# A change to a kernel

A Trainium2 kernel in raw Bass. Each change is traced through the code before it is run; then its result is given, and at the end why.

## The inputs

The reference program's inputs, by name, type and shape:

~~~text
x: float32 [2048, 512]
adj: float32 [2048, 2048]
L0_gnn_adj_scaling_factor: float32 []
L0_gnn_weight: float32 [512, 512]
L0_gnn_wgt_alpha: float32 []
L0_gnn_act_alpha: float32 []
L0_gnn_act_alpha2: float32 []
L1_gnn_W1: float32 [512, 64]
L1_gnn_W2: float32 [64, 64]
L1_gnn_W3: float32 [512, 64]
L1_gnn_U1_0: float32 [512, 512]
L1_gnn_U1_1: float32 [512, 512]
L1_gnn_U2_0: float32 [512, 512]
L1_gnn_U2_1: float32 [512, 512]
L1_gnn_gamma: float32 [512]
L1_gnn_beta: float32 [512]
~~~

## The kernel

This version passes the check below. Parts that the changes do not touch are left out, as marked.

~~~python
import numpy as np
import concourse.bass as bass
from concourse import mybir
from contextlib import ExitStack
F32, F16, I32 = mybir.dt.float32, mybir.dt.float16, mybir.dt.int32
ALU, ACT, AX = mybir.AluOpType, mybir.ActivationFunctionType, mybir.AxisListType
P = 128
N, D, DA = 2048, 512, 64
T = N // P
KC = D // P
G = 4
NG = T // G
CH = 512
NC = N // CH
ROUND = 12582912.0
# ... lines 16 to 43 left out
R_FIRST = 9
R_LATE = 4
R_BEHIND = ((0, 1, 1, 1), (1, 3, 4, 3))
# ... lines 47 to 50 left out
def diffusion(s, g):
    first = R_FIRST + sum(R_BEHIND[s][:g]) + s * (T - R_LATE)
    return [divmod(first + j, T) for j in range(R_BEHIND[s][g])]
# ... lines 54 to 61 left out
class Chain:
    def __init__(self, eng, sem, base=0):
        self.eng, self.sem, self.base, self.n = eng, sem, base, 0
    def __call__(self, ins, behind=0):
        self.n += 1
        ins.then_inc(self.sem, 1)
        self.eng.wait_ge(self.sem, self.base + self.n - behind)
    def free(self, ins):
        self.n += 1
        ins.then_inc(self.sem, 1)
def build(nc, x, adjT, scal, w, W1T, W2, W3, U10, U11, U20, U21, gamma, beta, out):
    ctx = ExitStack()
    with ctx:
# ... lines 75 to 92 left out
        E = sb("E", [P, 2 * G, N], F32)
# ... lines 94 to 97 left out
        AT, ET = turns[:, 0, :, :, :], turns[:, 1, :, :, :]
# ... lines 99 to 121 left out
        sc = sb("sc", [P, 32], F32)
# ... lines 123 to 156 left out
        wq = E[:, 7, 0:N // 2].bitcast(F16).rearrange("p (k d) -> p k d", k=KC)
# ... lines 158 to 160 left out
        w_raw = ET[:, :, :, :].rearrange("p h t c -> p (h t c)").bitcast(F32).rearrange("p (k d) -> p k d", k=KC)
# ... lines 162 to 167 left out
        (s_const, s_ident, s_scal, s_win, s_uin, s_wsmall, s_gb, s_vmean, s_wstat, s_wvar, s_lnvar, s_quantw, s_wscale,
         s_uscaled, s_upart_h, s_upart_l, s_lnpow, s_xq, s_xqT, s_xqTc, s_mm1, s_mm1r, s_sup, s_w12, s_wpk) = [sem(n) for n in (
            "s_const", "s_ident", "s_scal", "s_win", "s_uin", "s_wsmall", "s_gb", "s_vmean", "s_wstat", "s_wvar", "s_lnvar",
            "s_quantw", "s_wscale", "s_uscaled", "s_upart_h", "s_upart_l", "s_lnpow", "s_xq", "s_xqT", "s_xqTc",
            "s_mm1", "s_mm1r", "s_sup", "s_w12", "s_wpk")]
# ... lines 173 to 195 left out
        c_dve, c_act = sem("c_dve"), sem("c_act")
# ... lines 197 to 230 left out
        def _(sp):
            sp.dma_start(w_raw, weights_src(w)).then_inc(s_win, 16)
            sp.dma_start(sc[:, 0:4], scal.partition_broadcast(P)).then_inc(s_scal, 16)
# ... lines 234 to 333 left out
            def r_span(rs, a, b):
# ... lines 335 to 337 left out
                else:
                    with sp.Fori(a, b, 2) as t:
# ... lines 340 to 376 left out
            def pairs(s, g):
                last = s == 1 and g == NG - 1
                if last:
# ... lines 380 to 385 left out
                for i in range(G):
# ... lines 387 to 394 left out
                    if last and i == 1:
# ... lines 396 to 398 left out
                    if last and i == 2:
# ... lines 400 to 427 left out
        def _(pool):
# ... lines 429 to 438 left out
            for m, v in ((ident, 1.0), (id_sw, SW), (ident32, 1.0), (minus, -1.0), (minus_e, -1.0 / SE)):
                q.affine_select(out=m[:, :], in_=m[:, :], compare_op=ALU.not_equal, fill=v, base=0,
# ... lines 441 to 447 left out
            q.tensor_tensor(sc[:, 11:12], sc[:, 10:11], powc[:, 0, 0:1], ALU.pow).then_inc(s_wscale, 1)
# ... lines 449 to 457 left out
            def u_lo(n):
                pool.wait_ge(s_upart_h, n + 1)
                q.tensor_tensor(u_parts[n][:, :, 1, :], u_raw, u_parts[n][:, :, 0, :],
                                ALU.subtract).then_inc(s_upart_l, 1)
# ... lines 462 to 466 left out
            def x_lo(n, halves):
                pool.wait_ge(s_xf, n + 1)
                pool.wait_ge(s_xh, n + 1)
                q.tensor_tensor(halves[:, 1, :], XF[:, :], halves[:, 0, :], ALU.subtract).then_inc(s_xl, 1)
            def pk_lo(n, s, t, before, count):
# ... lines 472 to 474 left out
                q.tensor_tensor(Plz[0:DA, i], PKf[0:DA, :], Phh[0:DA, i], ALU.subtract).then_inc(s_pklo, 1)
                pool.wait_ge(s_pklo, 2 * n + 1 + OPEN)
                q.tensor_tensor(Khl[DA:P, s, i], PKf[DA:P, :], Khl[DA:P, s, i], ALU.subtract).then_inc(s_pklo, 1)
                pool.wait_ge(s_pklo, 2 * n + 2 + OPEN)
            def v_lo(m, halves=VHL):
                pool.wait_ge(s_vh, m + 1)
                q.tensor_tensor(halves[:, 1, :], RT[:, :], halves[:, 0, :], ALU.subtract).then_inc(s_vl, 1)
            def of(halves, t):
                return halves[:, bass.ds(t, 1), :, :].rearrange("p o h d -> p (o h) d")
            def l0(t):
                pool.wait_ge(s_var, t + 1)
                q.tensor_tensor(sc[:, 14:15], sc[:, 13:14], powc[:, 0, 0:1], ALU.pow).then_inc(s_pow, 1)
# ... lines 487 to 496 left out
            with pool.Fori(2, T) as t:
# ... lines 498 to 509 left out
            def r_span(rs, a, b):
                with pool.Fori(a, b) as t:
                    r_sum(rs, t, a >= T - R_LATE)
            def post(t, last=False):
                if last:
# ... lines 515 to 517 left out
                q.tensor_tensor(XHL[:, 1, :], WF[:, :], XHL[:, 0, :], ALU.subtract).then_inc(s_wl, 1)
                if not last:
# ... lines 520 to 545 left out
        def _(pe):
            mm, tr = nc.tensor.matmul, nc.tensor.transpose
            pe.wait_ge(s_ident, 10)
            pe.wait_ge(s_const, 4)
            pe.wait_ge(s_vmean, 1)
            mm(LB[0][:, 0:2], mean_w[:, :], sc[:, 5:7], start=True, stop=True).then_inc(s_wstat, 1)
            pe.wait_ge(s_wsmall, 48)
            for k in range(KC):
                i = mm(LB[1][:, k * DA:(k + 1) * DA], w1t[:, k * P:(k + 1) * P], w2s, start=True, stop=True)
            i.then_inc(s_w12, 1)
            pe.wait_ge(s_quantw, 1)
            banks = (AB, RB)
            def xq_transposed(b, i):
                t = b * G + i
                pe.wait_ge(s_xq, b + 1)
                pe.wait_ge(s_xqTc, max(t - 1, 0) + OPEN)
                for k in range(KC):
                    ins = tr(TB[i % 2][:, :].bitcast(F16)[:, k * P:(k + 1) * P], xq[b % 2][:, i, k * P:(k + 1) * P], ident[:, :])
                ins.then_inc(s_xqT, 1)
            def xq_product(b, i):
                t = b * G + i
                pe.wait_ge(s_xqTc, t + 1 + OPEN)
                pe.wait_ge(s_mm1r, max(t - 1, 0) + OPEN)
                for k in range(KC):
                    ins = mm(banks[i % 2][:, :], XT[:, i % 2, k, :], wq[:, k, :], start=(k == 0), stop=(k == KC - 1))
                ins.then_inc(s_mm1, 1)
            for b in range(NG):
                xq_transposed(b, 0)
                for i in range(1, G):
                    xq_transposed(b, i)
                    xq_product(b, i - 1)
                xq_product(b, G - 1)
            def adj_product_hi(t, h):
                pe.wait_ge(s_ah, t + 1)
                pe.wait_ge(s_x1, t)
                for j in range(T):
                    mm(AB[:, :], turns[:, h, 0, j, :], sup[:, j, :], start=(j == 0), stop=False)
            def adj_product_lo(t, h, n=None):
                pe.wait_ge(s_al, t + 1)
                for j in range(T):
                    if j == T // 4 and n is not None:
                        x_halves_turned(n)
                    mm(AB[:, :], turns[:, h, 1, j, :], sup[:, j, :], start=False, stop=(j == T - 1))
                pe.wait_ge(s_part, t + 1)
                mm(LB[0][:, 0:1], key_sums[:, h, :], powc[:, 1, 0:1], start=True, stop=True).then_inc(s_mm2, 1)
            def three(dst, hi, lo, whi, wlo, first=True, last=True):
                n = 0
                for a, b in ((hi, whi), (lo, whi), (hi, wlo)):
                    for k in range(KC):
                        i = mm(dst, a(k), b(k), start=(first and n == 0), stop=(last and n == 3 * KC - 1))
                        n += 1
                return i
            xh, xl = (lambda k: XT[:, 0, k, :]), (lambda k: XT[:, 1, k, :])
            def turned(bank, src):
                for k in range(KC):
                    i = mm(bank[:, k * P:(k + 1) * P], src(k), ident32[:, :], is_transpose=True,
                           start=(k == 0), stop=(k == KC - 1), skip_group_check=True)
                return i
            def less(bank, hi, unit):
                return mm(bank[:, :], unit[:, :], hi, start=False, stop=True, skip_group_check=True)
            def x_halves_turned(n):
                pe.wait_ge(s_pkc, n + OPEN)
                pe.wait_ge(s_xh, n + 1)
                pe.wait_ge(s_xl, n + 1 + OPEN)
                for h in range(2):
                    for k in range(KC):
                        c = h * KC + k
                        i = tr(XB[:, :].bitcast(F16)[:, c * P:(c + 1) * P],
                               XR[:, bass.ds(n, 1), h, k * P:(k + 1) * P].rearrange("p o d -> p (o d)"), ident[:, :])
                i.then_inc(s_xT, 1)
            def x_turned(n):
                pe.wait_ge(s_pkc, T + OPEN)
                pe.wait_ge(s_wf, n - T + OPEN)
                pe.wait_ge(s_xf, n + 1)
                turned(XB, lambda k: XF[:, k * P:(k + 1) * P]).then_inc(s_xT, 1)
            def x_rest(n):
                pe.wait_ge(s_xTh, n - T + 1)
                less(XB, XT[:, 0, :, :].rearrange("p k c -> p (k c)"), minus).then_inc(s_xTs, 1)
            def pk_product(n, bank):
                three(bank[:, 0:P], lambda k: WPK[:, k, 0, :], lambda k: WPK[:, k, 1, :], xh, xl).then_inc(s_pk, 1)
            def post0(n):
                pe.wait_ge(s_xTc, n + 1)
                pe.wait_ge(s_ue, n + OPEN)
# ... lines 629 to 634 stand in the diff
                pk_product(n, XB)
                pe.wait_ge(s_ue, n + OPEN)
                three(UB[:, :], xh, xl, lambda k: U10p[:, k, 0, :], lambda k: U10p[:, k, 1, :]).then_inc(s_u, 1)
                pe.wait_ge(s_ve, n + OPEN)
                three(RB[:, :], xh, xl, lambda k: U11p[:, k, 0, :], lambda k: U11p[:, k, 1, :]).then_inc(s_v, 1)
            pe.wait_ge(s_sup, NG)
            adj_product_hi(0, 0)
# ... lines 642 to 648 stand in the diff
                post0(t - 1)
            with pe.Fori(1, T - 1, 2) as odd:
                layer0(odd, 1)
                layer0(odd + 1, 0)
            layer0(T - 1, 1)
            x_halves_turned(T - 1)
            post0_last(T - 1)
            def logits_chunk(s, gq, t, c):
                m = NC * (t + s * T) + c
                if gq or isinstance(t, int):
                    pe.wait_ge(s_lc, m - 1 + OPEN)
                elif c >= 2:
                    pe.wait_ge(s_lc, NC * t + c - 1 + OPEN)
                else:
                    pe.wait_ge(s_lc, NC * t + OPEN)
                keys = Khl[:, s, c * CH:(c + 1) * CH]
                mm(LB[c % 2][:, :], Phh[:, bass.ts(t, P)], keys, start=True, stop=False)
                mm(LB[c % 2][:, :], Plz[:, bass.ts(t, P)], keys, start=False, stop=True).then_inc(s_lf, 1)
            def logits(s, g):
                pe.wait_ge(s_pklo, 2 * T * (s + 1) + OPEN)
                if s + g == 0:
                    pe.wait_ge(s_x1, T)
                if g == 0:
                    r = s * (T - R_LATE)
                    if s:
                        pe.wait_ge(s_xf, 2 * T)
                    for t in range(G):
                        for c in range(NC):
                            logits_chunk(s, s * NG, t, c)
                            n = 2 * (NC * t + c)
                            if s == 0 and n == R_HI - 2:
                                pe.wait_ge(s_vl, T + OPEN)
                            r_products(0, r, r % 2, (AB, RB)[r % 2], n, n + 2)
                    return
                with pe.Fori(g * G, g * G + G) as t:
                    for c in range(NC):
                        logits_chunk(s, s * NG + g, t, c)
            def r_products(rs, t, odd, bank, a, b):
                r = t + rs * T
                vs = XR if rs else VR
                if rs and isinstance(t, int) and t == 0 and a == 0:
                    pe.wait_ge(s_vr, 16)
                    pe.wait_ge(s_vl, 2 * T - 1 + OPEN)
                for k in range(a, b):
                    if rs and isinstance(t, int) and t == 0 and k == R_HI - 2:
                        pe.wait_ge(s_vl, 2 * T + OPEN)
                    if k == 0:
                        pe.wait_ge(s_atinh[odd], 8 * r - 8 * odd + 16)
                    if k == R_HI:
                        pe.wait_ge(s_atinl, 16 * r + 16)
                    j = k // 2 if k < R_HI else k - R_HI
                    if k < R_HI:
                        i = mm(bank[:, :], at_hi[odd][:, j, :], vs[:, j, k % 2, :], start=(k == 0), stop=False)
                    else:
                        i = mm(bank[:, :], AT[:, 1, j, :], vs[:, j, 0, :], start=False, stop=(k == R_ALL - 1))
                    if k == R_HI - 1:
                        i.then_inc(s_rh, 1)
                    if k == R_ALL - 1:
                        i.then_inc(s_r, 1)
            def bank_free(s, c):
                kind, t = BANK_USES[s][c - 2]
                if kind == "r":
                    pe.wait_ge(s_re, t + 1 + OPEN)
                elif s == 0:
                    pe.wait_ge(s_xf, t + T + 1)
                else:
                    pe.wait_ge(s_ue, t + 2 * T + 1 + OPEN)
            def r_one(rs, t):
                woven = rs == 0 and t in (0, T - R_LATE)
                if not woven:
                    pe.wait_ge(s_re, t - 1 + rs * T + OPEN)
                r_products(rs, t, t % 2, (AB, RB)[t % 2], R_HI if woven else 0, R_ALL)
            def r_span(rs, a, b):
                with pe.Fori(a, b, 2) as t:
                    if a != T - R_LATE + 1:
                        pe.wait_ge(s_re, t - 1 + rs * T + OPEN)
                    r_products(rs, t, 1, RB, 0, R_ALL)
                    pe.wait_ge(s_re, t + rs * T + OPEN)
                    r_products(rs, t + 1, 0, AB, 0, R_ALL)
            def e_turned(qq, slot, c):
# ... lines 729 to 747 left out
            def u_product(t):
# ... lines 749 to 754 left out
                three(UB[:, :], xh, xl, lambda k: UW[:, k, 0, :], lambda k: UW[:, k, 1, :], first=False).then_inc(s_u, 1)
# ... lines 756 to 850 left out
        def _(act):
# ... lines 852 to 862 left out
            def support_out(t):
                act.wait_ge(s_mm1, t + 1 + OPEN)
                a(to_round[:, t, :], (AB, RB)[t % 2][:, :], ACT.Copy, scale=sc[:, 22:23]).then_inc(s_mm1r, 1)
            def support_rounded(b):
                tiles = slice(G * b, G * b + G)
                act.wait_ge(s_lifted, b + 1)
                a(sup[:, tiles, :], to_round[:, tiles, :], ACT.Copy, bias=-ROUND).then_inc(s_sup, 1)
# ... lines 870 to 911 left out
            def post0(t, last=False):
                if last:
# ... lines 914 to 917 left out
                if not last:
# ... lines 919 to 924 left out
                if not last:
# ... lines 926 to 937 left out
            with act.Fori(2, T - 1) as t:
# ... lines 939 to 998 left out
            def r_span(rs, a, b):
                late = a >= T - R_LATE
                with act.Fori(a, b, 2) as t:
# ... lines 1002 to 1049 left out
                e_lo(qq, 2)
                e_hi(qq, 3)
                if post:
                    xT_hi(t - 1 + T)
                if ahead:
                    act.wait_ge(s_tf, NC * (qq + 1) + OPEN)
                    logits_out(qq + 2 * G, slot, (0, 1))
                e_lo(qq, 3)
                if more:
                    e_hi(qq + 1, 0)
                if post:
                    xT_lo(t - 1 + T)
                    post_out(t - 1)
                if more:
                    e_lo(qq + 1, 0)
                    e_hi(qq + 1, 1)
                if post:
                    w_out(t - 1)
                if ahead:
                    logits_out(qq + 2 * G, slot, (2, 3))
                    if s:
                        squared(qq + 2 * G, slot)
                a_out(s, g, t, slot, bank_of(s, g, R_BEHIND[s][g] + i))
                if more:
                    e_lo(qq + 1, 1)
                    e_hi(qq + 1, 2)
                if post:
                    pk(t - 1 + T, 1, t - 1, UB)
            def group_start(s, g):
                t, rows = G * g, diffusion(s, g)
                if s == 0 and g:
                    xT_hi(t - 1 + T)
                    xT_lo(t - 1 + T)
                    post_out(t - 1)
                    w_out(t - 1)
                    if g < NG - 1:
                        terms(s, g + 1, range(early(g + 1)))
                    pk(t - 1 + T, 1, t - 1, UB)
                for j, (rs, r) in enumerate(rows):
                    r_out(rs, r, bank_of(s, g, j), half=(j < len(rows) - 1))
                    if s and j == 0 and 0 < g < NG - 1:
                        terms(s, g + 1, range(early(g + 1)))
                e_hi(t + s * T, 0)
                e_hi(t + s * T, 1)
            def pairs(s, g):
                for i in range(G):
                    tile(s, g, i)
            def last_post():
                xT_hi(2 * T - 1)
                xT_lo(2 * T - 1)
                pk(2 * T - 1, 1, T - 1, UB)
                w_out(T - 1)
                post_out(T - 1)
            step_order(0, logits, terms, r_one, r_span, group_start, pairs, last_post)
            step_order(1, logits, terms, r_one, r_span, group_start, pairs, last_post)
        @block.vector
        def _(dve):
            v = nc.vector
            ch = Chain(dve, c_dve)
            dve.wait_ge(s_win, 16)
            for k in range(KC):
                i = v.bn_stats(st6[:, k, :], w_raw[:, k, :])
            ch(i)
            ch(v.bn_aggr(sc[:, 16:18], st6[:, :, :].rearrange("p a b -> p (a b)")))
            ch(v.tensor_tensor(sc[:, 6:7], sc[:, 16:17], sc[:, 16:17], ALU.mult))
            ch(v.tensor_tensor(sc[:, 6:7], sc[:, 6:7], sc[:, 17:18], ALU.add))
            dve.wait_ge(s_scal, 16)
            v.tensor_copy(sc[:, 5:6], sc[:, 16:17]).then_inc(s_vmean, 1)
            dve.wait_ge(s_wstat, 1)
            NW = D * D
            ch(v.tensor_copy(sc[:, 7:9], LB[0][:, 0:2]))
            ch(v.tensor_tensor(sc[:, 9:10], sc[:, 7:8], sc[:, 7:8], ALU.mult))
            ch(v.tensor_tensor(sc[:, 9:10], sc[:, 8:9], sc[:, 9:10], ALU.subtract))
            v.tensor_scalar(sc[:, 10:11], sc[:, 9:10], NW / (NW - 1.0), None, ALU.mult).then_inc(s_wvar, 1)
            ch(v.reciprocal(sc[:, 18:22], sc[:, 0:4]))
            ch(v.tensor_scalar(sc[:, 22:23], sc[:, 2:3], 1.0 / 15, None, ALU.mult))
            ch(v.tensor_scalar(sc[:, 23:24], sc[:, 1:2], 1.0 / 7, None, ALU.mult))
            ch(v.tensor_scalar(sc[:, 24:25], sc[:, 3:4], 1.0 / (15 * SA), sc[:, 0:1], ALU.mult, ALU.mult))
            ch(v.tensor_tensor(sc[:, 24:25], sc[:, 24:25], sc[:, 18:19], ALU.mult))
            dve.wait_ge(s_wscale, 1)
# ... lines 1130 to 1137 stand in the diff
                    (ch if i == G - 1 else ch.free)(v.bn_stats(st6[:, i, :], x_all[:, G * b + i, :]))
                for i in range(G):
                    (ch if i == G - 1 else ch.free)(v.bn_aggr(mv[:, G * b + i, :], st6[:, i, :]))
                tiles = slice(G * b, G * b + G)
                v.tensor_scalar(rstd[:, tiles], mv[:, tiles, 1], EPS, None, ALU.add).then_inc(s_lnvar, 1)
            ch.free(v.memset(pre[:, :, :, :], 0.0))
            ch.free(v.memset(ge[:, :, :], 0.0))
            ch(v.memset(flag[:, :], 0.0))
            def quantise_x(b):
                tiles = slice(G * b, G * b + G)
                dve.wait_ge(s_lnpow, b + 1)
                for i in range(G):
                    t = G * b + i
                    (ch if i == G - 1 else ch.free)(v.tensor_scalar(
                        to_round[:, t, :], x_all[:, t, :], mv[:, t, 0:1], rstd[:, t:t + 1], ALU.subtract, ALU.mult))
                u = to_round[:, tiles, :]
                ch(v.tensor_scalar(u, u, 0.0, sc[:, 20:21], ALU.max, ALU.mult))
                ch(v.tensor_scalar(u, u, 1.0, 15.0, ALU.min, ALU.mult))
                if b >= 2:
                    dve.wait_ge(s_xqT, G * (b - 1) + OPEN)
                else:
                    dve.wait_ge(s_quantw, 1)
                v.tensor_scalar(xq[b % 2], u, ROUND, ROUND, ALU.add, ALU.subtract).then_inc(s_xq, 1)
            def quantise_support(b):
                tiles = slice(G * b, G * b + G)
                dve.wait_ge(s_mm1r, G * (b + 1) + OPEN)
                u = to_round[:, tiles, :]
                ch(v.tensor_scalar(u, u, sc[:, 23:24], 0.0, ALU.mult, ALU.max))
                ch(v.tensor_scalar(u, u, sc[:, 21:22], 15.0, ALU.mult, ALU.mult))
                if b < NG - 1:
                    v.tensor_scalar(u, u, 15.0, ROUND, ALU.min, ALU.add).then_inc(s_lifted, 1)
                else:
                    ch(v.tensor_scalar(u, u, 15.0, ROUND, ALU.min, ALU.add))
                    v.tensor_scalar(sup[:, tiles, :], u, ROUND, None, ALU.subtract).then_inc(s_sup, 1)
            def wpk_parts(ct):
                dve.wait_ge(s_w12, 1)
                ct(v.tensor_scalar(AD[:, 0:KC * DA], LB[1][:, 0:KC * DA], SW, None, ALU.mult))
                ct(v.tensor_scalar(AD[:, KC * DA:2 * KC * DA], w3s.rearrange("p k d -> p (k d)"), SW, None, ALU.mult))
                for wi in range(2):
                    src = AD[:, wi * KC * DA:(wi + 1) * KC * DA].rearrange("p (k c) -> p k c", k=KC)
                    c = slice(wi * DA, (wi + 1) * DA)
                    v.tensor_copy(WPK[:, :, 0, c], src).then_inc(s_wpk, 1)
                    dve.wait_ge(s_wpk, 2 * wi + 1)
                    v.tensor_tensor(WPK[:, :, 1, c], src, WPK[:, :, 0, c], ALU.subtract).then_inc(s_wpk, 1)
            def adj_sums(t):
                dve.wait_ge(s_raw, 16 * t + 16)
                v.tensor_reduce(key_sums[:, t % 2, :], raw[:, t % 2, :].rearrange("p (j c) -> p c j", j=T), AX.X,
                                ALU.add).then_inc(s_part, 1)
            def adj_lo(t):
                dve.wait_ge(s_ah, t + 1)
                v.scalar_tensor_tensor(turns[:, t % 2, 1, :, :].rearrange("p t c -> p (t c)"), raw[:, t % 2, :], SA,
                                       turns[:, t % 2, 0, :, :].rearrange("p t c -> p (t c)"), ALU.mult,
# ... lines 1190 to 1204 stand in the diff
                dve.wait_ge(s_diag, t)
                ct(v.tensor_tensor(own, raw[:, t % 2, bass.ts(t, P)], ident32[:, :], ALU.add))
                dve.wait_ge(s_diagout, 16 * t)
# ... lines 1208 to 1218 stand in the diff
                ct(v.tensor_scalar(sc[:, 25:26], LB[0][:, 0:1], 2.0, 1.0, ALU.mult, ALU.add))
                ct(v.tensor_scalar(sc[:, 25:26], sc[:, 25:26], 1e-12, SA, ALU.max, ALU.mult))
                v.scalar_tensor_tensor(X1T, AB[:, :], sc[:, 24:25], x_all[:, t, :], ALU.mult, ALU.add).then_inc(s_x1, 1)
                dve.wait_ge(s_x1, t + 1)
                ct(v.bn_stats(st6[:, 0, :], X1T))
                ct.free(v.reciprocal(rinv[:, bass.ds(t, 1)], sc[:, 25:26]))
                ct(v.bn_aggr(mv[:, 0, :], st6[:, 0, :]))
                v.tensor_scalar(sc[:, 13:14], mv[:, 0, 1:2], EPS, None, ALU.add).then_inc(s_var, 1)
                dve.wait_ge(s_pow, t + 1)
# ... lines 1228 to 1237 stand in the diff
            layer0(T - 1, True)
            base -= 3
            base += per0 * T
            def row(k):
                return g4[:, k, :]
            def pair(k):
                return g4[:, k:k + 2, :]
            junk = [WS[:, :].bitcast(mybir.dt.bfloat16)[:, h * N:(h + 1) * N] for h in range(2)]
            def s_of(e, t, k, op):
                return v.scalar_tensor_tensor(junk[t % 2], e, g4[:, k, t:t + 1], e, op, ALU.mult,
                                              accum_out=g4[:, F_, t:t + 1])
            def both(k):
                return g4[:, k:k + 1, :].broadcast_to([P, 2, G])
            def bisect(e, t):
                c = slice(t, t + 1)
                lo, hi, u, f, tgt, a1, a2 = (g4[:, k, c] for k in (LO, HI, U, F_, TGT, A1, A2))
                v.memset(lo, E_LOW)
                v.memset(hi, E_TOP)
                v.drain()
                with dve.Fori(0, BISECT):
                    v.tensor_tensor(u, lo, hi, ALU.add)
                    v.drain()
                    v.tensor_scalar(u, u, 0.5, None, ALU.mult)
                    v.drain()
                    s_of(e, t, U, ALU.is_ge)
                    v.drain()
                    v.tensor_tensor(a1, f, tgt, ALU.is_ge)
                    v.drain()
                    v.tensor_tensor(a2, a1, u, ALU.mult)
                    v.scalar_tensor_tensor(u, a1, 2 * E_TOP, u, ALU.mult, ALU.add)
                    v.drain()
                    v.tensor_tensor(lo, lo, a2, ALU.max)
                    v.tensor_tensor(hi, hi, u, ALU.min)
                    v.drain()
                v.tensor_copy(g4[:, THR, c], lo)
                v.drain()
            def rank_equals(e, t):
                thr, rest, a2 = g4[:, THR, t:t + 1], g4[:, A1, t:t + 1], g4[:, A2, t:t + 1]
                s_of(e, t, THR, ALU.is_gt)
                v.reciprocal(a2, thr)
                v.drain()
                v.tensor_tensor(rest, g4[:, TGT, t:t + 1], g4[:, F_, t:t + 1], ALU.subtract)
                v.drain()
                v.tensor_tensor(rest, rest, a2, ALU.mult)
                v.drain()
                v.tensor_scalar(rest, rest, 1.0, None, ALU.add)
                c16 = WS[:, :].bitcast(F16)
                cnt = [c16[:, 0:N], c16[:, N:2 * N]]
                v.tensor_scalar(cnt[0], e, thr, None, ALU.is_equal)
                v.drain()
                def running(bufs, k, size):
                    sh = 1
                    while sh < size:
                        a, b = bufs[k], bufs[1 - k]
                        v.tensor_tensor(b[:, :, sh:], a[:, :, sh:], a[:, :, :size - sh], ALU.add)
                        v.tensor_copy(b[:, :, :sh], a[:, :, :sh])
                        v.drain()
                        k, sh = 1 - k, 2 * sh
                    return k
                k = running([u.rearrange("p (b r) -> p b r", r=RUN) for u in cnt], 0, RUN)
                runs = cnt[k].rearrange("p (b r) -> p b r", r=RUN)
                free = [cnt[1 - k][:, h * (N // RUN):(h + 1) * (N // RUN)].unsqueeze(1) for h in range(2)]
                v.tensor_copy(free[0], runs[:, :, RUN - 1].unsqueeze(1))
                v.drain()
                before = free[running(free, 0, N // RUN)][:, 0, :N // RUN - 1]
                v.tensor_tensor(runs[:, 1:, :], runs[:, 1:, :], before.unsqueeze(2).broadcast_to([P, N // RUN - 1, RUN]),
                                ALU.add)
                v.drain()
                v.tensor_scalar(cnt[k], cnt[k], rest, None, ALU.is_ge)
                v.drain()
                v.scalar_tensor_tensor(cnt[k], e, thr, cnt[k], ALU.is_equal, ALU.mult)
                v.drain()
                v.scalar_tensor_tensor(e, cnt[k], 1.0, e, ALU.is_lt, ALU.mult)
                v.drain()
            def slots_of(g):
                first = (g % 2) * G
                return [(first + t, t) for t in range(G)], bass.ds(first, G)
            def largest(g, gq, ct, part):
                for slot, t in slots_of(g)[0][part]:
                    dve.wait_ge(s_lc, NC * G * gq + NC * (t + 1) + OPEN)
# ... lines 1318 to 1327 left out
            def first_guess(g, gq, ct):
                tiles, sl = slots_of(g)
                def moments():
# ... lines 1331 to 1338 left out
                    ct(v.scalar_tensor_tensor(row(VAR), row(MSQ), 1.0 / N, row(A1), ALU.mult, ALU.subtract))
# ... lines 1340 to 1352 left out
            def search(g, gq, ct):
# ... lines 1354 to 1356 left out
                if s == 0:
# ... lines 1358 to 1361 left out
                    ct.free(v.tensor_tensor(row(LNU), row(LNU), row(MEAN), ALU.subtract))
# ... lines 1363 to 1366 left out
                for it in range(SEARCH_N):
# ... lines 1368 to 1379 left out
                    ct(v.tensor_tensor(row(D_), row(F_), row(TGT), ALU.subtract))
                    ct.free(v.copy_predicated(pair(HI), gi2[:, 0:2, :], pair(U)))
                    ct(v.copy_predicated(pair(LO), gi2[:, 2:4, :], pair(U)))
                    if it == 0:
# ... lines 1384 to 1389 left out
                        ct(v.scalar_tensor_tensor(row(A1), row(A1), 0.0, row(A2), ALU.min, ALU.subtract))
                        ct(v.scalar_tensor_tensor(row(A1), row(A1), -1.0, row(U), ALU.mult, ALU.mult))
                        ct(v.tensor_tensor(row(U), row(A1), row(B0), ALU.min))
                    elif it < SEARCH_N - 1:
                        ct(v.tensor_tensor(g4[:, DU:WD + 1, :], g4[:, U:DHI + 1, :], g4[:, UP:DLO + 1, :], ALU.subtract))
# ... lines 1395 to 1399 left out
                        ct(v.tensor_tensor(pair(S0), g4[:, U:LO + 1:LO - U, :], pair(S0), ALU.subtract))
# ... lines 1401 to 1419 left out
            def settle(g, gq, ct):
# ... lines 1421 to 1432 left out
                for slot, t in tiles:
                    ct(v.tensor_scalar(WS[:, :], E[:, slot, :], g4[:, HI, t:t + 1], None, ALU.subtract))
# ... lines 1435 to 1448 left out
                ct.free(v.tensor_tensor(h8[:, :, :], pre[:, 0, :, 9:], many(THR), ALU.subtract))
# ... lines 1450 to 1507 left out
            start = base
            for s in range(2):
                SEARCH_N = SEARCH[s]
                for g in range(NG):
                    ct = Chain(dve, c_dve, start)
# ... lines 1513 to 1529 left out
            ch = Chain(dve, c_dve, start)
            dve.wait_ge(s_gb, 32)
            for b, (t0, t1) in enumerate(FIN):
# ... lines 1533 to 1537 left out
                ch.free(v.tensor_tensor(x1, x1, wide(bet), ALU.add))
# ... lines 1539 to 1544 left out
                for t in range(k):
                    ch(v.bn_stats(st6[:, t, :], y[:, t, :]))
                for t in range(k):
                    ch(v.bn_aggr(mv[:, t0 + t, :], st6[:, t, :]))
                v.tensor_scalar(frs[:, t0:t1], mv[:, t0:t1, 1], EPS * SV * SV, None, ALU.add).then_inc(s_fvar, 1)
                dve.wait_ge(s_frs, b + 1)
                for t in range(k):
                    m = t0 + t
                    ch.free(v.tensor_scalar(y[:, t, :], y[:, t, :], mv[:, m, 0:1], frs[:, m:m + 1],
                                            ALU.subtract, ALU.mult))
                dve.wait_ge(c_dve, ch.base + ch.n)
                ch(v.tensor_tensor(y, y, wide(gam), ALU.mult))
# ... lines 1557 to 1578 left out
~~~

## The check

Each version is built for the chip and then run in the instruction-level simulator with its race detector on. The run must end, and the outputs must be finite and agree with the reference within bounds. A version can fail by a data race, a semaphore race, a deadlock, NaN or inf, wrong values, a read of memory that it has not written, or a refusal by the build. The simulator fills memory that was never written with NaN and refuses most reads of bytes that still belong to an earlier tile.

## Change 1, to the kernel above

~~~diff
--- before.py
+++ after.py
@@ -629,6 +629,7 @@
                 three(UB[:, :], xh, xl, lambda k: U10p[:, k, 0, :], lambda k: U10p[:, k, 1, :]).then_inc(s_u, 1)
                 pe.wait_ge(s_ve, n + OPEN)
                 three(RB[:, :], xh, xl, lambda k: U11p[:, k, 0, :], lambda k: U11p[:, k, 1, :]).then_inc(s_v, 1)
+                pe.wait_ge(s_wpk, 4)
                 pk_product(n, XB)
             def post0_last(n):
                 pe.wait_ge(s_xTc, n + 1)
@@ -642,7 +643,6 @@
             adj_product_lo(0, 0)
             pe.wait_ge(s_upart_h, 2)
             pe.wait_ge(s_upart_l, 2)
-            pe.wait_ge(s_wpk, 4)
             def layer0(t, h):
                 adj_product_hi(t, h)
                 adj_product_lo(t, h, t - 1)
@@ -1130,8 +1130,7 @@
             ch(v.tensor_scalar(w_raw, w_raw, sc[:, 7:8], sc[:, 11:12], ALU.subtract, ALU.mult))
             ch(v.tensor_scalar(w_raw, w_raw, sc[:, 19:20], 1.0, ALU.mult, ALU.min))
             ch(v.tensor_scalar(w_raw, w_raw, -1.0, 7.0, ALU.max, ALU.mult))
-            ch(v.tensor_scalar(w_raw, w_raw, ROUND, ROUND, ALU.add, ALU.subtract))
-            v.tensor_copy(wq, w_raw).then_inc(s_quantw, 1)
+            v.tensor_scalar(wq, w_raw, ROUND, ROUND, ALU.add, ALU.subtract).then_inc(s_quantw, 1)
             for b in range(NG):
                 dve.wait_ge(s_xin[b], 16)
                 for i in range(G):
@@ -1190,15 +1189,14 @@
                                        ALU.subtract).then_inc(s_al, 1)
             quantise_x(0)
             quantise_x(1)
-            adj_sums(0)
+            quantise_x(2)
             quantise_support(0)
-            quantise_x(2)
+            quantise_x(3)
             quantise_support(1)
-            quantise_x(3)
             quantise_support(2)
-            wpk_parts(ch)
             quantise_support(3)
             adj_lo(0)
+            adj_sums(0)
             base = ch.n
             per0 = 9
             def own_block(t, ct):
@@ -1208,11 +1206,12 @@
                 ct(v.tensor_scalar(diag[:, t % 2, 0, :], own, SA, None, ALU.mult))
                 v.scalar_tensor_tensor(diag[:, t % 2, 1, :], own, SA, diag[:, t % 2, 0, :], ALU.mult,
                                        ALU.subtract).then_inc(s_diag, 1)
-            def layer0(t, last=False):
+            def layer0(t, last=False, first=False):
                 ct = Chain(dve, c_dve, t * per0 + base)
                 if not last:
                     adj_sums(t + 1)
                     adj_lo(t + 1)
+                if not last and not first:
                     own_block(t + 1, ct)
                 dve.wait_ge(s_mm2, t + 1)
                 dve.wait_ge(s_x1out, 16 * t + OPEN)
@@ -1228,10 +1227,17 @@
                 dve.wait_ge(s_xl, t + OPEN)
                 ct(v.tensor_scalar(tmp, X1T, mv[:, 0, 0:1], sc[:, 14:15], ALU.subtract, ALU.mult))
                 v.tensor_scalar(XF[:, :], tmp, 0.0, SX, ALU.max, ALU.mult).then_inc(s_xf, 1)
-                assert ct.n == per0 - (3 if last else 1)
-            own_block(0, ch)
+                assert ct.n == per0 - (3 if last or first else 1)
             base = ch.n
-            with dve.Fori(0, T - 1) as t:
+            layer0(0, first=True)
+            ct = Chain(dve, c_dve, base + per0 - 3)
+            own_block(0, ct)
+            own_block(1, ct)
+            wpk_parts(ct)
+            base += ct.n - 2
+            v.tensor_copy(sc[:, 26:27], sc[:, 25:26]).then_inc(c_dve, 1)
+            dve.wait_ge(c_dve, base + per0)
+            with dve.Fori(1, T - 1) as t:
                 layer0(t)
                 v.tensor_copy(sc[:, 26:27], sc[:, 25:26]).then_inc(c_dve, 1)
             dve.wait_ge(c_dve, base + per0 * (T - 1))
~~~

### Trace

1. Hunks in order.
 - PE `post0(n)`: adds `pe.wait_ge(s_wpk, 4)` before `pk_product(n, XB)`.
 - PE prologue: removes the same wait before `def layer0`.
 - DVE weights: merges the in-place rounding and the copy to `wq` into one `tensor_scalar`; one `ch` count fewer.
 - DVE prologue: order becomes x0, x1, x2, s0, x3, s1, s2, s3, `adj_lo(0)`, `adj_sums(0)`; `wpk_parts(ch)` leaves.
 - DVE `layer0`: new `first` flag skips `own_block(t + 1)`; the assert follows.
 - DVE driver: `layer0(0, first=True)`, then `own_block(0)`, `own_block(1)`, `wpk_parts` on a new chain, a copy, a wait, and `Fori(1, T - 1)`.

2. Fused rounding. `v.tensor_scalar(wq, w_raw, ROUND, ROUND, ALU.add, ALU.subtract)` reads fp32 and writes fp16. Is the intermediate still rounded at fp32? The Trainium skill's VectorE page gives FP32 internal compute, so adding 12582912 rounds to an integer and subtracting returns it. Values lie within ±7, exact in fp16. `quantise_x` writes `xq` by the same form, and PE consumes it as fp16. The preceding `ch` waits for the clamp that feeds `w_raw`, and `s_quantw` still rises on the last reader of `w_raw`. The count loss is absorbed because `base = ch.n` is read afterwards.

3. Prologue order, as a deadlock question. `quantise_x(2)` waits `s_xqT` at 4 (plus OPEN), now before `quantise_support(0)`. PE reaches transpose 3 after `xq_product(0, 1)`. It needs `s_xqTc` up to 2 and early `s_mm1r` counts, all fed by batch 0, whose `s_xq` is already raised. `support_rounded(0)` needs `s_lifted` 1, which comes from `quantise_support(0)`, itself needing `s_mm1r` 4. Could ACT sit in `support_rounded(0)` before supplying what transpose 3 needs? If it did so before `support_out(3)`, the old order would hang too, since support 0 needs `s_mm1r` 4. Product 3 follows transpose 3, so by then `s_xqT` has reached 4. No cycle.

4. `quantise_x(3)` waits `s_xqT` at 8 and now precedes `quantise_support(1)`. Transpose 7 follows `xq_product(1, 1)`, which wants `s_mm1r` 4. `support_rounded(1)` on ACT wants `s_lifted` 2, possible only after `s_mm1r` 8, hence after transpose 7. ACT may be held at `support_rounded(0)`, but `s_lifted` 1 has already been issued. Supports 1, 2 and 3 then need products of batches whose `s_xq` is already up. Overwriting `xq[0]` and `xq[1]` stays behind the `s_xqT` waits, and `to_round` tiles are disjoint by `b`. The order holds.

5. `adj_sums(0)` after `adj_lo(0)`. PE's `adj_product_lo(0, 0)` waits `s_part` 1 only before the final key-sum matmul. `adj_lo(0)` waits `s_ah` 1, as before. DVE needs nothing from PE between these two, so `s_part` arrives. The raw-reload gate is in left-out SP lines; both reads precede any need for raw tile 2.

6. Counts, with B = `ch.n` at the new `base = ch.n`. `layer0(0, first=True)` starts at B. Without the two `ct` calls of `own_block` it ends at n = 6 = 9 - 3, and the assert passes. The new chain has base B + 9 - 3 = B + 6. `own_block(0)` gives 2, `own_block(1)` 2 and `wpk_parts` 2, so n = 6 and the count is B + 12. `base += 6 - 2` makes B + 4. The copy raises the count to B + 13, and the wait is `base + per0` = B + 13.

7. Loop trips: t = 1 starts at 9 + B + 4 = B + 13, which agrees. t = 7 starts at B + 67, and six trips after B + 13 give B + 67. After t = 14 the count is B + 139, and the wait is B + 4 + 135 = B + 139. `layer0(15, True)` adds 6, giving B + 145; `base - 3 + 144` is also B + 145. The later chains start correctly.

8. Is `own_block(0)` too late for its operands? It reads `raw[:, 0, 0:128]` after `layer0(0)`. `adj_lo` and `adj_sums` no longer imply that this read is done. In the passing loop `own_block(t + 1)` also follows `adj_sums(t + 1)` and `adj_lo(t + 1)`, so those two counts could not protect its read there either. The natural gate is `s_diag`, still raised once per block in order; SP's own line is left out.

9. Could `layer0(0)` wait on diag 0? It needs `s_raw` 32, `s_ah` 2, `s_mm2` 1 and `s_pow` 1, while `s_x1out` and `s_xl` are at OPEN. Raw and turns have two slots, so tile 1 is not a reuse of tile 0's slot. PE's `s_mm2` 1 depends on `s_sup`, `s_ah`, `s_al`, `s_part`. A queue that emits diag 0 before loading raw 1 would close a cycle, and that order is left out. `own_block(1)` waits `s_diagout` 16. The old code demanded that count before `s_x1` 1, so that count does not need later layer work.

10. PE and `s_wpk`. PE `layer0(1)` needs `s_x1` 1, `s_ah` 2, `s_al` 2 and `s_part` 2, all raised in DVE `layer0(0)`. Then `post0(0)` runs U and V and waits `s_wpk` 4. DVE reaches `wpk_parts` after the two `own_block` calls and before DVE `layer0(1)`, needing only `s_w12` there, raised in PE's prologue. No cycle. First use of `WPK` is `pk_product(0, XB)`, behind the new wait; `post0_last(15)` comes later on the same PE queue.

11. `wpk_parts` operands at the new place. `LB[1]` was written before `s_w12`; the PE lines shown next write it in `logits_chunk`, behind `s_pklo`, which depends on `pk_product` and so on `s_wpk`. Key sums go to `LB[0]`. The scratch `AD` and `w3s` are defined in left-out lines; an alias with layer-0 buffers cannot be excluded. Within `wpk_parts`, `ct` orders the `AD` writes before the reads, and `s_wpk` orders high halves before low.

12. `own` is rewritten in `own_block(1)` behind `dve.wait_ge(s_diag, 1)`, so the prior reader has finished; `diag` alternates slots. The wait closes it.

13. Weighing: the counts close exactly, the reorders have producers ahead, and the riskiest new access is the late `WPK` write against `pk_product(0, XB)`, closed by `pe.wait_ge(s_wpk, 4)` in `post0`. The residue is unseen: SP's order around diag 0, and aliases of `AD` and `w3s`. A pass is expected; a race would be the likeliest alternative.

Verdict before the run: it passes the check (chance of passing: 71 in 100).

### Result

The version passed the check. It also gave the right result on a Trainium2 chip.

## Why change 1 passed

A near version failed with a data race:

~~~text
RaceCondition: Single-core race (core 0)
READ(E) without proper synchronization with prior op WRITE(E) which is DVE instruction #130, but this READ is only synchronized with DVE instructions through #127.
Prior Instruction I-10359 : DVE TensorTensor out=[dt.float32@E_set+13568:[[16384, 128], [1, 128]]] in=[dt.float32@E_set:R[DVE_tmp_10366][[16384, 128], [1, 128]], dt.float32@ident32_set:[[128, 128], [1, 128]]] op=AluOpType.add  update:S[c_dve]++1
[cut]
~~~

From that version to this one:

~~~diff
--- before.py
+++ after.py
@@ -1235,5 +1235,5 @@
             own_block(1, ct)
             wpk_parts(ct)
-            base += ct.n - 3
+            base += ct.n - 2
             v.tensor_copy(sc[:, 26:27], sc[:, 25:26]).then_inc(c_dve, 1)
             dve.wait_ge(c_dve, base + per0)
~~~

The place most easily broken is the semaphore count of `c_dve` across the moved blocks. The code's rule is that `Chain` waits for `base + n`, so its base must equal the increments already made.

With B = `ch.n` at `base = ch.n`, `layer0(0, first=True)` makes 6 increments, and the new chain's six calls (two, two, two) bring B + 12. `base += ct.n - 2` gives B + 4. The copy makes B + 13, and `dve.wait_ge(c_dve, base + per0)` waits for exactly B + 13. `dve.Fori(1, T - 1)` then starts trip 1 at 9 + B + 4 = B + 13.

The near version's `ct.n - 3` gives B + 3, so trip 1's chain starts at B + 12, and every trip's chain starts one below the real count. Each `ct` wait can be met before its own instruction finishes. The message's prior write, a `TensorTensor` add with `ident32` and `update:S[c_dve]++1`, is the write of `own` in `own_block`. The message cuts off the reader; it is likely the following `tensor_scalar` that reads `own`. The Trainium skill's VectorE page says the automatic per-op DRAIN does not make a same-engine read after write safe: it measured stale reads with no semaphore between two consecutive DVE ops.

The late `wpk_parts` holds because `pe.wait_ge(s_wpk, 4)` precedes the first `pk_product`.

The trace in hindsight. The forecast was right. Steps 6 and 7 decided it: B + 13, B + 67, B + 139 and B + 145 all recount.

Step 10 is false in "all raised in DVE `layer0(0)`": its list includes `s_ah`, which DVE's `adj_lo` waits on with `dve.wait_ge(s_ah, t + 1)`, and no printed DVE line raises it. `s_x1`, `s_al` and `s_part` are raised there, so the conclusion stands.

Step 13 named the `WPK` write as riskiest, while the near version broke on the count.

Steps 8, 9 and 11 rested on left-out lines: the reload gate of `raw`, SP's order around diag 0, and aliases of `AD` and `w3s`. The pass settles these for the tested run.

To carry over. When calls are moved between counted semaphore chains, recount the increments made before each new base, including trailing copies, and compare them with the first, middle and last loop trips; a base one too low lets a VectorE read pass its own engine's unfinished write.
